# A change to a kernel

A Trainium2 kernel in raw Bass. Each change is traced through the code before it is run; then its result is given, and at the end why.

## The inputs

From the reference program:

~~~python
kernel_name = 'mk_prb_d1_jaxref_r8_2b400a'
_drawn_inputs = setup_inputs
def setup_inputs(seed: int=0):
    np.random.seed(seed)
    _w = jnp.asarray
    def _L0_attn_setup():
        import jax, jax.numpy as jnp
        import numpy as np
        B, S, D, H, F = (4, 1024, 128, 16, 64)
        DK = D // H
        EPS = 1e-06
        def _heads(x, W, b):
            y = jnp.einsum('bsd,de->bse', x, W) + b
            return y.reshape(x.shape[0], x.shape[1], H, DK).transpose(0, 2, 1, 3)
        key = jax.random.key(seed)
        ks = jax.random.split(key, 6)
        scale = 1.0 / np.sqrt(D)
        x = jax.random.normal(ks[0], (B, S, D), dtype=jnp.float32)
        Wq = jax.random.normal(ks[1], (D, D), dtype=jnp.float32) * scale
        Wk = jax.random.normal(ks[2], (D, D), dtype=jnp.float32) * scale
        Wv = jax.random.normal(ks[3], (D, D), dtype=jnp.float32) * scale
        Wo = jax.random.normal(ks[4], (D, D), dtype=jnp.float32) * scale
        rw = jax.random.normal(ks[5], (H, DK, F), dtype=jnp.float32) / np.sqrt(DK)
        zb = jnp.zeros((D,), dtype=jnp.float32)
        return {'x': x, 'Wq': Wq, 'bq': zb, 'Wk': Wk, 'bk': zb, 'Wv': Wv, 'bv': zb, 'Wo': Wo, 'bo': zb, 'rw': rw}
    _L0_attn_in = _L0_attn_setup()
    def _L0_ffn_setup():
        import jax, jax.numpy as jnp
        import numpy as np
        E, H, I = (8, 128, 512)
        B, S = (4, 256)
        key = jax.random.key(seed)
        k0, k1, k2, k3 = jax.random.split(key, 4)
        s = 0.02
        return {'hidden_states': jax.random.normal(k0, (B, S, H), dtype=jnp.float32), 'w1': jax.random.normal(k1, (E, H, I), dtype=jnp.float32) * s, 'b1': jnp.zeros((E, I), dtype=jnp.float32), 'w2': jax.random.normal(k2, (E, I, H), dtype=jnp.float32) * s, 'b2': jnp.zeros((E, H), dtype=jnp.float32), 'wr': jax.random.normal(k3, (H, E), dtype=jnp.float32) * s, 'br': jnp.zeros((E,), dtype=jnp.float32)}
    _L0_ffn_in = _L0_ffn_setup()
    _d = {'L0_attn_x': _L0_attn_in['x'], 'L0_attn_Wq': _L0_attn_in['Wq'], 'L0_attn_bq': _L0_attn_in['bq'], 'L0_attn_Wk': _L0_attn_in['Wk'], 'L0_attn_bk': _L0_attn_in['bk'], 'L0_attn_Wv': _L0_attn_in['Wv'], 'L0_attn_bv': _L0_attn_in['bv'], 'L0_attn_Wo': _L0_attn_in['Wo'], 'L0_attn_bo': _L0_attn_in['bo'], 'L0_attn_rw': _L0_attn_in['rw'], 'L0_ffn_w1': _L0_ffn_in['w1'], 'L0_ffn_b1': _L0_ffn_in['b1'], 'L0_ffn_w2': _L0_ffn_in['w2'], 'L0_ffn_b2': _L0_ffn_in['b2'], 'L0_ffn_wr': _L0_ffn_in['wr'], 'L0_ffn_br': _L0_ffn_in['br']}
    _x0 = _d['L0_attn_x']
    _d['L0_attn_x'] = jax.random.normal(jax.random.fold_in(jax.random.key(seed), 1), (16, 256, 128), dtype=_x0.dtype)
    del _x0
    return _d
def setup_inputs(seed=0):
    import zlib
    import numpy as np
    out = dict(_drawn_inputs(seed))
    spreads = {'L0_attn_bq': (0.0, 0.8),
     'L0_attn_bk': (0.0, 0.8),
     'L0_attn_bv': (0.0, 0.1),
     'L0_attn_bo': (0.0, 0.1),
     'L0_ffn_b1': (0.0, 0.636),
     'L0_ffn_b2': (0.0, 0.1),
     'L0_ffn_br': (0.0, 0.1)}
    factors = {}
    for name, (base, spread) in spreads.items():
        noise = np.random.default_rng([zlib.crc32(name.encode()), seed]).standard_normal(out[name].shape)
        drawn = base * np.exp(spread * noise) if base else spread * noise
        out[name] = jnp.asarray(drawn.astype(out[name].dtype))
    for name, factor in factors.items():
        out[name] = (out[name] * factor).astype(out[name].dtype)
    return out
~~~

## The kernel

This version passes the check below. Parts that the changes do not touch are left out, as marked.

~~~python
from contextlib import ExitStack
import concourse.bass as bass
from concourse import mybir
F32 = mybir.dt.float32
F32R = mybir.dt.float32r
BF16 = mybir.dt.bfloat16
I32 = mybir.dt.int32
ALU = mybir.AluOpType
ACT = mybir.ActivationFunctionType
AX = mybir.AxisListType
P = 128
D = 128
NBATCH, S = 16, 256
K = S // P
TILES = NBATCH * K
ROWS = NBATCH * S
H, DK, F = 16, 8, 64
G = 4
GH = H // G
GD = GH * DK
NC = H * F // P
HD = D // NC
TB = 2 * HD
E, I = 8, 512
IB = I // P
SLOTS = TILES + E - 1
XW = D + 2
CB = 2
CT = CB * K
CN = CB * S
CHUNKS = NBATCH // CB
VW = D + E
RT = 8
AHEAD = 16
PARTS = [(0, 2), (2, 8), (8, AHEAD)]
FIRST_MOVES = 4
KF_MOVES = {i: 1 for i in range(FIRST_MOVES, 14)} | {14: 2}
QF_MOVES = {i: 2 for i in range(FIRST_MOVES, 14)}
# ... lines 39 to 50 stand in the diff
def build(nc, x, Wq, bq, Wk, bk, Wv, bv, Wo, bo, rw, w1, b1, w2, b2, wr, br, out):
    ctx = ExitStack()
    with ctx:
        def sb(name, shape, dt):
            return ctx.enter_context(nc.sbuf_tensor(name, shape, dt))
        def sem(name):
            return ctx.enter_context(nc.semaphore(name))
        def strided(ap, dims):
            return bass.AP(ap.tensor, ap.offset, [list(ap.ap[0])] + [list(d) for d in dims])
        sorted_x = nc.dram_tensor("sorted_x", [SLOTS * P, XW], F32, kind="Internal").ap()
        w1x = nc.dram_tensor("w1x", [E * P, WX], F32, kind="Internal").ap()
        ident = sb("ident", [P, P], F32)
        before = sb("before", [P, P], BF16)
# ... lines 64 to 68 left out
        wo_sb = sb("wo_sb", [P, D], F32)
# ... lines 70 to 77 left out
        ln_eps = sb("ln_eps", [P, 1], F32)
        bias_vro = sb("bias_vro", [P, VW + D], F32)
        bias_v, bias_r, bias_o = bias_vro[:, 0:D], bias_vro[:, D:VW], bias_vro[:, VW:VW + D]
        b2_all = sb("b2_all", [P, E * D], F32)
        b1_in = sb("b1_in", [E * IB, P], F32)
        b1_T = sb("b1_T", [P, E * IB], F32)
        w2_sb = sb("w2_sb", [P, E * IB * D], F32)
        x_all = sb("x_all", [P, NBATCH, K * D], F32)
        rows_all = sb("rows_all", [P, TILES, XW], F32)
        xnT = [sb(f"xnT{n}", [P, CN], F32) for n in range(2)]
        q_all = sb("q_all", [P, NBATCH * S], F32)
        k_all = sb("k_all", [P, NBATCH * S], F32)
        v_all = sb("v_all", [P, TILES, VW], F32)
        logits = v_all[:, :, D:VW]
        v_ones = [sb(f"v_ones{n}", [P, K, NC, 2 * HD], F32) for n in range(2)]
# ... lines 93 to 97 left out
        q_feat = [sb(f"q_feat{n}", [P, NC, S], F32) for n in range(2)]
# ... lines 99 to 101 left out
        ka = [sb(f"ka{n}", [P, S], F32) for n in range(2)]
        pk = [sb(f"pk{n}", [P, S // TB, 2, TB], F32) for n in range(2)]
        pk_tok = sb("pk_tok", [P, 2 * S // TB, TB], F32)
        inv_den = sb("inv_den", [P, 2 * S // TB, 2], F32)
        attn_tok = sb("attn_tok", [P, S], F32)
        attn_T = [sb(f"attn_T{n}", [P, S], F32) for n in range(2)]
        warm = sb("warm", [P, 1], F32)
# ... lines 109 to 126 left out
        slot_no_i = sb("slot_no_i", [P, SLOTS], I32)
        slot_no = sb("slot_no", [P, SLOTS], F32)
        passed = sb("passed", [P, SLOTS, E], F32)
        expert_f = sb("expert_f", [P, SLOTS], F32)
        expert_no = sb("expert_no", [P, SLOTS], I32)
# ... lines 132 to 138 left out
        w1_slot = [sb(f"w1_slot{u}", [P, WX], F32) for u in range(W1_RING)]
# ... lines 140 to 143 left out
        feat = [ctx.enter_context(nc.psum_tensor(f"feat{n}", [P, 1024], F32)) for n in range(2)]
        kv_ps_t = ctx.enter_context(nc.psum_tensor("kv_bank", [P, 512], F32))
        kt_ps_t = ctx.enter_context(nc.psum_tensor("kt_bank", [P, 512], F32))
        o_ps_t = ctx.enter_context(nc.psum_tensor("o_bank", [P, 512], F32))
        w_ps_t = ctx.enter_context(nc.psum_tensor("w_bank", [P, 512], F32))
        xnT_bank = [kv_ps_t[:, :], kt_ps_t[:, :]]
        q_bank = [feat[n][:, 0:CN] for n in range(2)]
        k_bank = [feat[n][:, CN:2 * CN] for n in range(2)]
        v_bank = [t[:, 0:K * VW].rearrange("p (k n) -> p k n", k=K) for t in (o_ps_t, w_ps_t)]
        rank_bank = w_ps_t[:, 0:E * TILES].rearrange("p (e t) -> p e t", e=E)
# ... lines 154 to 159 stand in the diff
        y_bank = [o_ps_t[:, 0:D], kt_ps_t[:, 0:D]]
        zeroed = sem("zeroed")
        ones_made = sem("ones_made")
        eps_ready = sem("eps_ready")
        consts_ready = sem("consts_ready")
        rank_ready = sem("rank_ready")
        mask_ready = sem("mask_ready")
        bits_ready = sem("bits_ready")
        pool_step = sem("pool_step")
        x_in = [sem(f"x_in{c}") for c in range(CHUNKS)]
        wts_in, wo_in, rw_in = sem("wts_in"), sem("wo_in"), sem("rw_in")
        vro_in, b2_in = sem("vro_in"), sem("b2_in")
        b1_loaded, b1_ready, w1x_in = sem("b1_loaded"), sem("b1_ready"), sem("w1x_in")
        w2_in, filled = sem("w2_in"), sem("filled")
        stats_ready, mv_ready, std_ready, rstd_ready = sem("stats_ready"), sem("mv_ready"), sem("std_ready"), sem("rstd_ready")
        xn_ready, xn_dve = sem("xn_ready"), sem("xn_dve")
# ... lines 176 to 187 left out
        kv_ready, bias_ready, ka_ready, pk_ready = sem("kv_ready"), sem("bias_ready"), sem("ka_ready"), sem("pk_ready")
        pk_turned, inv_ready, tok_scaled, tok_ready = sem("pk_turned"), sem("inv_ready"), sem("tok_scaled"), sem("tok_ready")
# ... lines 190 to 192 left out
        w1_in = [sem(f"w1_in{u}") for u in range(W1_RING)]
# ... lines 194 to 201 left out
        def due(eng, s, n):
            if n > 0:
                eng.wait_ge(s, n)
# ... lines 205 to 207 left out
                    if lo <= j < hi:
                        eng.wait_ge(x_part_in[n], 16)
            else:
                eng.wait_ge(slot_in[j % SLOT_RING], 16 * (j // SLOT_RING))
        block = ctx.enter_context(nc.Block(no_gpsimd_drain=True))
        @block.sync
        def _(sp):
# ... lines 215 to 220 stand in the diff
            load_x(1)
            sp.dma_start(wvr_sb[:, 0:D], Wv).then_inc(wts_in, 16)
            sp.dma_start(wvr_sb[:, D:VW], wr).then_inc(wts_in, 16)
            sp.dma_start(bq_col[:, :], bq.rearrange("(p a) -> p a", a=1)).then_inc(wts_in, 16)
            sp.dma_start(bk_col[:, :], bk.rearrange("(p a) -> p a", a=1)).then_inc(wts_in, 16)
            load_x(2)
            for c in range(3, CHUNKS):
                load_x(c)
# ... lines 229 to 234 stand in the diff
            sp.dma_start(w1x[:, 0:I], w1.rearrange("e p n -> (e p) n")).then_inc(w1x_in, 16)
            sp.dma_start(w2_sb[:, :].rearrange("p (e a d) -> p e a d", e=E, a=IB),
                         w2.rearrange("e (a p) d -> p e a d", p=P)).then_inc(w2_in, 16)
            sp.wait_ge(b1_ready, 1)
            sp.dma_start(w1x[:, I:WX].rearrange("(e p) a -> p e a", p=P),
                         b1_T[:, :].rearrange("p (e a) -> p e a", a=IB)).then_inc(w1x_in, 16)
            w1_reg = [sp.alloc_register(f"w1_of{n}") for n in range(2)]
            def load_w1(j):
                sp.reg_load(w1_reg[j % 2], expert_no[0:1, j:j + 1])
                e = sp.snap(w1_reg[j % 2], min_val=0, max_val=E - 1)
                due(sp, hid_ps, j - W1_RING + 1)
                due(sp, hid_ready, IB * (j - W1_RING + 1))
                sp.dma_start(w1_slot[j % W1_RING][:, :], w1x[bass.ds(e * P, P), :]).then_inc(w1_in[j % W1_RING], 16)
            def store_res(b):
                sp.wait_ge(r_ready, b + 1)
                sp.dma_start(out_b[b], res[b % R_RING][:, :]).then_inc(r_stored[b % R_RING], 16)
            def load_x_part(n):
                lo, hi = PARTS[n]
                sp.dma_start(slots_all[:, lo:hi, :], sorted_x[lo * P:hi * P, :].rearrange("(j p) w -> p j w", p=P)) \
                    .then_inc(x_part_in[n], 16)
            def load_slot(j):
                u = j % SLOT_RING
                sp.wait_ge(y_out[(j - SLOT_RING) % Y_RING], 16 * ((j - SLOT_RING) // Y_RING + 1))
                sp.dma_start(slot_rows[u][:, :], sorted_x[j * P:(j + 1) * P, :]).then_inc(slot_in[u], 16)
            for b in range(NBATCH - 6):
                store_res(b)
            sp.wait_ge(w1x_in, 32)
            sp.wait_ge(placed, 3)
            for j in range(W1_RING):
                load_w1(j)
            sp.wait_ge(x_moved, 16 * TILES)
            load_x_part(0)
            load_x_part(1)
            store_res(NBATCH - 6)
# ... lines 269 to 278 stand in the diff
        @block.gpsimd
        def _(pool):
            steps = [0]
            def then(ins):
                steps[0] += 1
                ins.then_inc(pool_step, 1)
                pool.wait_ge(pool_step, steps[0])
            pool.memset(ln_eps[:, :], LN_EPS).then_inc(eps_ready, 1)
            then(pool.memset(ident[:, :], 0.0))
            pool.affine_select(out=ident[:, :], in_=ident[:, :], compare_op=ALU.not_equal, fill=1.0, base=0,
                               pattern=[[-1, P]], channel_multiplier=1).then_inc(consts_ready, 1)
            pool.memset(ones_b[:, :], 1.0).then_inc(consts_ready, 1)
            pool.iota(row_i[:, :], [[0, 1]], base=0, channel_multiplier=1).then_inc(mask_ready, 1)
            def normalise(c):
                pool.wait_ge(rstd_ready, c + 1)
                for t in range(c * CT, c * CT + NORM[c]):
# ... lines 295 to 301 stand in the diff
                normalise(c)
            pool.memset(ones_f[:, :], 1.0).then_inc(ones_made, 1)
            for c in range(4, CHUNKS):
                normalise(c)
            then(pool.memset(before[:, :], 1.0))
            pool.affine_select(out=before[:, :], in_=before[:, :], compare_op=ALU.is_gt, fill=0.0, base=0,
                               pattern=[[1, P]], channel_multiplier=-1).then_inc(mask_ready, 1)
# ... lines 309 to 314 left out
            then(pool.iota(slot_no_i[:, :], [[1, SLOTS]], base=0, channel_multiplier=0))
            pool.tensor_copy(slot_no[:, :], slot_no_i[:, :]).then_inc(mask_ready, 1)
            pool.iota(rows_all[:, :, D + 1:XW].bitcast(I32), [[K * P, NBATCH], [1, K]], base=0, channel_multiplier=K) \
                .then_inc(mask_ready, 1)
            def out_bias(b):
                pool.wait_ge(kv_ready, 2 * (b + 1))
                due(pool, pk_ready, 2 * (b - 1))
                pool.tensor_scalar(o_bias[b % 2][:, :], kv_sum[b % 2][:, :], EPS, den_eps[:, 0:1], ALU.mult, ALU.add) \
                    .then_inc(bias_ready, 1)
            def spread_v(b):
                pool.wait_ge(v_saved, b + 1)
                due(pool, kv_ps, b - 1)
                pool.tensor_tensor(v_ones[b % 2][:, :, :, 0:HD],
                                   v_all[:, K * b:K * (b + 1), 0:D].rearrange("p k (c d) -> p k c d", d=HD),
                                   strided(bias_v, [(0, K), (HD, NC), (1, HD)]), ALU.add).then_inc(v_spread, 1)
            def add_out_bias(b):
                pool.tensor_tensor(x_all[:, b, :], x_all[:, b, :], strided(bias_o, [(0, K), (1, D)]), ALU.add).then_inc(x_biased, 1)
            def move(t):
                pool.indirect_dma_start(sorted_x, bass.IndirectOffsetOnAxis(ap=place_i[:, t:t + 1], axis=0),
                                        rows_all[:, t, :], None).then_inc(x_moved, 16)
            pool.wait_ge(vro_in, 16 * 3)
            spread_v(0)
            pool.wait_ge(xn_dve, CHUNKS)
# ... lines 338 to 343 left out
            for i in range(NBATCH):
# ... lines 345 to 350 left out
                if i + 1 < NBATCH:
# ... lines 352 to 356 left out
                if i < FIRST_MOVES:
                    for b in range(NBATCH // FIRST_MOVES * i, NBATCH // FIRST_MOVES * (i + 1)):
                        add_out_bias(b)
            out_bias(NBATCH - 1)
            def put(j):
                pool.wait_ge(y_ready, j + 1)
                pool.indirect_dma_start(out_rows, bass.IndirectOffsetOnAxis(ap=slot_rows[j % SLOT_RING][:, D + 1:XW].bitcast(I32), axis=0),
                                        y_sb[j % Y_RING], None, bounds_check=ROWS - 1, oob_is_err=False,
                                        compute_op=ALU.add) \
                    .then_inc(y_out[j % Y_RING], 16)
            for u in range(R_RING):
                pool.wait_ge(r_stored[u], 16 * NBATCH // R_RING)
            for j in range(SLOTS):
                put(j)
            for u in range(Y_RING):
                pool.wait_ge(y_out[u], 16 * ((SLOTS - 1 - u) // Y_RING + 1))
# ... lines 373 to 390 stand in the diff
                        n = K * h + k
# ... lines 392 to 404 stand in the diff
                due(pe, q_dve, b)
                for k in range(K):
                    for g in range(G):
                        r = slice(GD * g, GD * (g + 1))
                        at = (g % 2) * 512 + k * GH * F
                        ins = pe.matmul(feat[g // 2][:, at:at + GH * F], k_all[r, b * S + k * P:b * S + (k + 1) * P],
                                        rw_bd[r, :], start=True, stop=True)
                ins.then_inc(kf_ps, 1)
            def q_features(b):
                pe.wait_ge(k_act, b + 1)
                pe.wait_ge(k_dve, b + 1)
                for half in range(2):
                    for g in range(G):
                        r = slice(GD * g, GD * (g + 1))
                        at = (g % 2) * 512 + half * S
                        ins = pe.matmul(feat[g // 2][:, at:at + S], rw_bd[r, half * P:(half + 1) * P],
                                        q_all[r, b * S:(b + 1) * S], start=True, stop=True)
                ins.then_inc(qf_ps, 1)
            def key_values(b):
                s = b % 2
                due(pe, kv_ready, 2 * b)
                pe.wait_ge(v_spread, b + 1)
                for par in range(2):
                    for k in range(K):
                        for j in range(G):
                            ins = pe.matmul(kv_bank[GD * j:GD * (j + 1), par, :], v_ones[s][:, k, 2 * j + par, :],
                                            k_feat[s][:, j * 2 * K + k * 2 + par, :], start=(k == 0), stop=(k == K - 1))
                ins.then_inc(kv_ps, 1)
            def turn(i):
                due(pe, ka_ready, i - 1)
                pe.wait_ge(kv_ready, 2 * i)
                for par in range(2):
                    ins = pe.transpose(kt_bank[:, par * P:(par + 1) * P], kv_T[(i - 1) % 2][:, par, :], ident[:, :])
                ins.then_inc(turn_ps, 1)
            def outputs(b):
                s = b % 2
# ... lines 441 to 450 stand in the diff
            def out_project(b):
                pe.wait_ge(tok_ready, b + 1)
                due(pe, r_ready, b)
                for k in range(K):
                    ins = pe.matmul(wo_bank[:, k * D:(k + 1) * D], attn_T[b % 2][:, k * P:(k + 1) * P], wo_sb[:, :],
                                    start=True, stop=True)
                ins.then_inc(wo_ps, 1)
            pe.wait_ge(rw_in, 16 * H)
            pe.wait_ge(qk_saved, 2 * CHUNKS)
            for i in range(NBATCH):
                k_features(i)
                if i == 1:
                    pe.wait_ge(spread, 2)
                    pe.wait_ge(mask_ready, 9)
                    pe.wait_ge(v_saved, 2 * CHUNKS)
                    pe.matmul(rank_bank, before[:, :], onehot[:, :, :], start=True, stop=False)
                    pe.matmul(rank_bank, ones_b[:, :], earlier[:, :, :], start=False, stop=True)
                    pe.matmul(count_bank, ones_b[:, :], strided(upto[:, 0, TILES - 1:TILES], [(TILES, E)]),
                              start=True, stop=True).then_inc(counted, 1)
                    pe.wait_ge(b1_loaded, 16)
# ... lines 471 to 484 stand in the diff
                pe.reg_load(expert_reg[j % REGS], expert_no[0:1, j:j + 1])
            def expert_in(j):
                return pe.snap(expert_reg[j % REGS], min_val=0, max_val=E - 1)
            def turn_slot(j):
                rows_in(pe, j)
                due(pe, xsT_ready, j - 1)
                pe.transpose(xsT_bank[j % 2], slot_rows[j % SLOT_RING][:, 0:D], ident[:, :]).then_inc(xsT_ps, 1)
            def up(j):
                bank = hid_bank[j % HID]
                pe.wait_ge(w1_in[j % W1_RING], 16 * (j // W1_RING + 1))
                pe.wait_ge(xsT_ready, j + 1)
                due(pe, hid_ready, IB * (j - HID + 1))
                for a in range(IB):
                    ins = pe.matmul(bank[:, a * P:(a + 1) * P], w1_slot[j % W1_RING][:, a * P:(a + 1) * P], xsT[j % X_RING][:, :],
                                    start=True, stop=True)
                ins.then_inc(hid_ps, 1)
            def down(j):
                u, bank = j % H_RING, y_bank[j % 2]
                e = expert_in(j)
                pe.wait_ge(hid_ready, IB * (j + 1))
                due(pe, y_ready, j - 1)
                for a in range(IB):
                    ins = pe.matmul(bank, hidden_T[u][:, a * P:(a + 1) * P], w2_sb[:, bass.ds(e * IB * D + a * D, D)],
                                    start=(a == 0), stop=(a == IB - 1))
                ins.then_inc(y_ps, 1)
            pe.wait_ge(placed, 3)
# ... lines 511 to 532 stand in the diff
                up(j)
                read_expert(j - 1)
                if j + 2 < SLOTS:
                    turn_slot(j + 2)
                down(j - 2)
            read_expert(SLOTS - 1)
            down(SLOTS - 2)
            down(SLOTS - 1)
        @block.scalar
# ... lines 542 to 549 stand in the diff
                act.activation(std[:, t], meanvar[:, t, 1], ACT.Sqrt, bias=ln_eps[:, 0:1]).then_inc(std_ready, 1)
            def save_xnT(c):
                act.wait_ge(xnT_ps, c + 1)
                due(act, v_ps, 2 * c - 2)
                act.activation(xnT[c % 2][:, :], xnT_bank[c % 2], ACT.Copy).then_inc(xnT_ready, 1)
            def save_qk(c, n):
                bank, bias, dst = ((q_bank, bq_col, q_all), (k_bank, bk_col, k_all))[n]
                act.wait_ge(qk_ps, 2 * c + n + 1)
                act.activation(dst[:, c * CN:(c + 1) * CN], bank[c % 2], ACT.Identity, bias=bias[:, 0:1]).then_inc(qk_saved, 1)
            def save_v(c, h):
                act.wait_ge(v_ps, 2 * c + h + 1)
                at = K * (CB * c + h)
# ... lines 562 to 588 stand in the diff
                due(act, kv_ps, b - 1)
                act.activation(k_feat[s][:, 0:2 * GH, 0:P], feat[0][:, :].rearrange("p (c n) -> p c n", n=P), ACT.Relu) \
                    .then_inc(k_act, 1)
            def q_relu(b):
# ... lines 593 to 607 stand in the diff
                due(act, o_ps, i - 2)
                act.activation(ka[i % 2][:, :], kt_bank[:, 0:S], ACT.Copy).then_inc(ka_ready, 1)
            act.wait_ge(mask_ready, 9)
            for i in range(NBATCH):
                k_relu(i)
                if i == 1:
                    act.wait_ge(gate_in, 1)
# ... lines 615 to 623 stand in the diff
                for a in range(IB):
# ... lines 625 to 632 stand in the diff
            gelu(2)
            for j in range(3, SLOTS):
                gelu(j)
        @block.vector
        def _(dve):
            dve.memset(rw_bd[:, :], 0.0).then_inc(zeroed, 1)
            def row_stats(c):
                dve.wait_ge(x_in[c], 16)
                for t in range(c * CT, (c + 1) * CT):
                    ins = dve.bn_stats(stats[:, t, :], x_all[:, t // K, (t % K) * D:(t % K + 1) * D])
                ins.then_inc(stats_ready, 1)
                dve.wait_ge(stats_ready, c + 1)
                for t in range(c * CT, (c + 1) * CT):
                    ins = dve.bn_aggr(meanvar[:, t, :], stats[:, t, :])
                ins.then_inc(mv_ready, 1)
            def row_scale(c):
                dve.wait_ge(std_ready, c + 1)
                t = slice(c * CT, (c + 1) * CT)
                dve.reciprocal(rstd[:, t], std[:, t]).then_inc(rstd_ready, 1)
            steps = [0]
            def then(ins):
                steps[0] += 1
                ins.then_inc(route, 1)
                dve.wait_ge(route, steps[0])
            def find_top(n):
                dve.wait_ge(v_saved, (n + 1) * RT // K)
                if n == 0:
                    dve.wait_ge(vro_in, 16 * 3)
                then(dve.tensor_tensor(logits[:, n * RT:(n + 1) * RT, :], logits[:, n * RT:(n + 1) * RT, :],
                                       strided(bias_r, [(0, RT), (1, E)]), ALU.add))
                for t in range(n * RT, (n + 1) * RT):
                    ins = dve.max(top8[:, t, :], logits[:, t, :])
                steps[0] += 1
                ins.then_inc(route, 1)
# ... lines 667 to 677 left out
            def normalise(c):
                dve.wait_ge(rstd_ready, c + 1)
                for t in range(c * CT + NORM[c], (c + 1) * CT):
                    ins = dve.tensor_scalar(rows_all[:, t, 0:D], x_all[:, t // K, (t % K) * D:(t % K + 1) * D],
                                            meanvar[:, t, 0:1], rstd[:, t:t + 1], ALU.subtract, ALU.mult)
                ins.then_inc(xn_dve, 1)
            dve.wait_ge(mask_ready, 1)
            then(dve.tensor_scalar(bit_i[:, 0:1], row_i[:, :], 3, 1, ALU.arith_shift_right, ALU.bitwise_and))
            then(dve.tensor_scalar(bit_i[:, 1:2], row_i[:, :], 4, 1, ALU.arith_shift_right, ALU.bitwise_and))
            then(dve.tensor_copy(bit_f[:, :], bit_i[:, :]))
# ... lines 688 to 702 stand in the diff
                        pick(c // 2)
            def scan_rows():
                flat = lambda m: m[:, :, :].rearrange("p e t -> p (e t)")
                then(dve.tensor_tensor_scan(flat(upto), flat(keep), flat(onehot), 0.0, ALU.mult, ALU.add))
            def list_earlier():
                dve.tensor_tensor(earlier[:, :, :], upto[:, :, :], onehot[:, :, :], ALU.subtract).then_inc(spread, 2)
                dve.tensor_tensor(gate_d[:, :], top8[:, :, 1], top8[:, :, 0], ALU.subtract).then_inc(gate_in, 1)
# ... lines 710 to 729 left out
            def compare_slots():
                dve.tensor_tensor(passed[:, :, :], strided(slot_no[:, 0:1], [(1, SLOTS), (0, E)]),
                                  strided(tiles_upto[:, 0:1], [(0, SLOTS), (1, E)]), ALU.is_ge).then_inc(slots_compared, 1)
# ... lines 733 to 736 left out
            def k_relu(b):
                s = b % 2
                dve.wait_ge(kf_ps, b + 1)
                due(dve, kv_ps, b - 1)
                dve.tensor_scalar(k_feat[s][:, 2 * GH:4 * GH, 0:P], feat[1][:, :].rearrange("p (c n) -> p c n", n=P),
                                  0.0, None, ALU.max).then_inc(k_dve, 1)
            def q_relu(b):
# ... lines 744 to 750 stand in the diff
                dve.wait_ge(x_biased, b + 1)
# ... lines 752 to 771 stand in the diff
                due(dve, turn_ps, b - 1)
                due(dve, bias_ready, b - 1)
                for par in range(2):
                    dve.scalar_tensor_tensor(out=kv_T[s][:, par, :], in0=kv_bank[:, par, 0:P],
                                             scalar=kv_bank[:, par, P:P + 1], in1=head_mask[:, :],
                                             op0=ALU.add, op1=ALU.mult,
                                             accum_out=kv_sum[s][:, par:par + 1]).then_inc(kv_ready, 1)
# ... lines 779 to 808 stand in the diff
                dve.tensor_copy(xsT[j % X_RING][:, :], xsT_bank[j % 2]).then_inc(xsT_ready, 1)
            b2_reg = [dve.alloc_register(f"b2_of{n}") for n in range(2)]
            def gate_b2(j):
                dve.reg_load(b2_reg[j % 2], expert_no[0:1, j:j + 1])
                e = dve.snap(b2_reg[j % 2], min_val=0, max_val=E - 1)
                rows_in(dve, j)
                dve.tensor_scalar(gated_b2[j % 2][:, :], b2_all[:, bass.ds(e * D, D)], slot_rows[j % SLOT_RING][:, D:D + 1], None,
                                  ALU.mult).then_inc(b2_gated, 1)
            def finish_y(j):
                dve.wait_ge(y_ps, j + 1)
                dve.wait_ge(b2_gated, j + 1)
                due(dve, y_out[j % Y_RING], 16 * (j // Y_RING))
                dve.scalar_tensor_tensor(out=y_sb[j % Y_RING], in0=y_bank[j % 2],
# ... lines 822 to 835 stand in the diff
            finish_y(0)
            for j in range(3, SLOTS):
                if j + 2 < SLOTS:
                    save_xsT(j + 2)
                gate_b2(j - 2)
                finish_y(j - 2)
            for j in range(SLOTS - 2, SLOTS):
                gate_b2(j)
                finish_y(j)
_NAMES = ["x", "Wq", "bq", "Wk", "bk", "Wv", "bv", "Wo", "bo", "rw", "w1", "b1", "w2", "b2", "wr", "br"]
def kernel(L0_attn_x, L0_attn_Wq, L0_attn_bq, L0_attn_Wk, L0_attn_bk, L0_attn_Wv, L0_attn_bv, L0_attn_Wo, L0_attn_bo,
# ... lines 847 to 858 left out
    out = nc.dram_tensor("out", [NBATCH, S, D], F32, kind="ExternalOutput").ap()
# ... lines 860 to 862 left out
~~~

## The check

Each version is built for the chip and then run in the instruction-level simulator with its race detector on. The run must end, and the outputs must be finite and agree with the reference within bounds. A version can fail by a data race, a semaphore race, a deadlock, NaN or inf, wrong values, a read of memory that it has not written, or a refusal by the build. The simulator fills memory that was never written with NaN and refuses most reads of bytes that still belong to an earlier tile.

## Change 1, to the kernel above

~~~diff
--- before.py
+++ after.py
@@ -39,12 +39,12 @@
 SLOT_RING = AHEAD
 Y_RING = 16
 R_RING = 4
-W1_RING = 4
+W1_RING = 6
 X_RING = 4
 H_RING = 4
 HID = 3
 REGS = 3
-NORM = [2] + [3] * (CHUNKS - 1)
+NORM = [0, 2, 2] + [3] * (CHUNKS - 3)
 WX = I + IB
 LN_EPS = 1e-5
 EPS = 1e-6
@@ -154,6 +154,7 @@
         count_bank = w_ps_t[:, E * TILES:E * TILES + E]
         kv_bank = kv_ps_t[:, 0:2 * (P + 1)].rearrange("p (a n) -> p a n", a=2)
         o_bank, kt_bank, wo_bank = o_ps_t[:, :], kt_ps_t[:, :], w_ps_t[:, 0:K * D]
+        last_bank = feat[0][:, 512:1024]
         b1_bank = w_ps_t[:, 512 - E * IB:512]
         hid_bank = [feat[0][:, 0:I], feat[0][:, I:2 * I], feat[1][:, 0:I]]
         xsT_bank = [feat[1][:, I:I + P], kv_ps_t[:, 0:P]]
@@ -215,6 +216,8 @@
             def load_x(c):
                 sp.dma_start(x_all[:, CB * c:CB * (c + 1), :],
                              x_b[CB * c:CB * (c + 1)].rearrange("b p n -> p b n")).then_inc(x_in[c], 16)
+            def every_row(v):
+                return bass.AP(v.tensor, v.offset, [[0, P]] + [list(d) for d in v.ap])
             load_x(0)
             sp.dma_start(wq_sb[:, :], Wq).then_inc(wts_in, 16)
             sp.dma_start(wk_sb[:, :], Wk).then_inc(wts_in, 16)
@@ -229,6 +232,12 @@
             sp.wait_ge(zeroed, 1)
             for h in range(H):
                 sp.dma_start(rw_bd[h * DK:(h + 1) * DK, (h % GH) * F:(h % GH + 1) * F], rw[h]).then_inc(rw_in, 16)
+            sp.dma_start(bias_v, every_row(bv)).then_inc(vro_in, 16)
+            sp.dma_start(bias_r, every_row(br)).then_inc(vro_in, 16)
+            sp.dma_start(bias_o, every_row(bo)).then_inc(vro_in, 16)
+            sp.dma_start(b1_in[:, :], b1.rearrange("e (a n) -> (e a) n", n=P)).then_inc(b1_loaded, 16)
+            sp.dma_start(b2_all[:, :], every_row(b2.rearrange("e d -> (e d)"))).then_inc(b2_in, 16)
+            sp.dma_start(wo_sb[:, :], Wo).then_inc(wo_in, 16)
             sp.wait_ge(ones_made, 1)
             sp.dma_start(sorted_x.rearrange("(j p) w -> p j w", p=P),
                          strided(ones_f[:, :], [(0, SLOTS), (1, XW)])).then_inc(filled, 16)
@@ -269,10 +278,8 @@
             load_x_part(2)
             for b in range(NBATCH - 5, NBATCH - 1):
                 store_res(b)
-            load_w1(W1_RING)
-            load_w1(W1_RING + 1)
             store_res(NBATCH - 1)
-            for j in range(W1_RING + 2, SLOTS):
+            for j in range(W1_RING, SLOTS):
                 load_w1(j)
                 if j + 2 >= AHEAD and j + 2 < SLOTS:
                     load_slot(j + 2)
@@ -295,7 +302,6 @@
                     ins = pool.tensor_scalar(rows_all[:, t, 0:D], x_all[:, t // K, (t % K) * D:(t % K + 1) * D],
                                              meanvar[:, t, 0:1], rstd[:, t:t + 1], ALU.subtract, ALU.mult)
                 ins.then_inc(xn_ready, 1)
-            normalise(0)
             then(pool.iota(rank_i[:, :, :], [[0, RT], [-1, E]], base=E, channel_multiplier=0))
             pool.tensor_copy(rank_w[:, :, :], rank_i[:, :, :]).then_inc(rank_ready, 1)
             for c in range(1, 4):
@@ -373,18 +379,20 @@
         @block.tensor
         def _(pe):
             def turn_rows(c):
-                pe.wait_ge(xn_ready, c + 1)
+                due(pe, xn_ready, c)
                 pe.wait_ge(xn_dve, c + 1)
                 due(pe, xnT_ready, c - 1)
                 for n in range(CT):
                     ins = pe.transpose(xnT_bank[c % 2][:, n * P:(n + 1) * P], rows_all[:, c * CT + n, 0:D], ident[:, :])
                 ins.then_inc(xnT_ps, 1)
-            def project(c):
+            def project_qk(c):
                 s = c % 2
                 pe.wait_ge(xnT_ready, c + 1)
                 due(pe, qk_saved, 2 * c - 2)
                 pe.matmul(q_bank[s], wq_sb[:, :], xnT[s][:, :], start=True, stop=True).then_inc(qk_ps, 1)
                 pe.matmul(k_bank[s], wk_sb[:, :], xnT[s][:, :], start=True, stop=True).then_inc(qk_ps, 1)
+            def project_v(c):
+                s = c % 2
                 for h in range(CB):
                     due(pe, v_saved, 2 * c - 1 + h)
                     for k in range(K):
@@ -392,13 +400,22 @@
                         ins = pe.matmul(v_bank[h][:, k, :], xnT[s][:, n * P:(n + 1) * P], wvr_sb[:, :],
                                         start=True, stop=True)
                     ins.then_inc(v_ps, 1)
+            def keep_warm(n):
+                for t in range(n):
+                    pe.transpose(xnT_bank[1][:, (t % CT) * P:(t % CT + 1) * P], ident[:, :], ident[:, :])
             pe.wait_ge(consts_ready, 2)
+            keep_warm(20)
             turn_rows(0)
+            keep_warm(4)
             pe.wait_ge(wts_in, 16 * 6)
             for c in range(CHUNKS):
+                if c == 0:
+                    project_qk(c)
                 if c + 1 < CHUNKS:
                     turn_rows(c + 1)
-                project(c)
+                if c > 0:
+                    project_qk(c)
+                project_v(c)
             def k_features(b):
                 s = b % 2
                 due(pe, q_act, b)
@@ -441,10 +458,12 @@
                 pe.wait_ge(ka_ready, b + 1)
                 pe.wait_ge(q_act, b + 1)
                 pe.wait_ge(q_dve, b + 1)
-                due(pe, pk_ready, 2 * b)
+                if b < NBATCH - 1:
+                    due(pe, pk_ready, 2 * b)
+                bank = o_bank if b < NBATCH - 1 else last_bank
                 for par in range(2):
                     for j in range(G):
-                        ins = pe.matmul(o_bank[GD * j:GD * (j + 1), par * S:(par + 1) * S],
+                        ins = pe.matmul(bank[GD * j:GD * (j + 1), par * S:(par + 1) * S],
                                         ka[(b + 1) % 2][:, par * P + GD * j:par * P + GD * (j + 1)],
                                         q_feat[s][:, 2 * j + par, :], start=True, stop=True)
                 ins.then_inc(o_ps, 1)
@@ -471,14 +490,14 @@
                     pe.transpose(b1_bank, b1_in[:, :], ident[0:E * IB, 0:E * IB]).then_inc(counted, 1)
                 if i >= 2:
                     outputs(i - 2)
+                if i >= 1:
+                    turn(i)
+                q_features(i)
                 if i == 3:
                     pe.wait_ge(placed, 1)
                     pe.wait_ge(wo_in, 16)
                 if i >= 3:
                     out_project(i - 3)
-                q_features(i)
-                if i >= 1:
-                    turn(i)
                 key_values(i)
             expert_reg = [pe.alloc_register(f"expert{n}") for n in range(REGS)]
             def read_expert(j):
@@ -511,22 +530,22 @@
             pe.wait_ge(w2_in, 16)
             pe.wait_ge(q_act, NBATCH)
             pe.wait_ge(q_dve, NBATCH)
-            turn_slot(0)
             outputs(14)
             turn(16)
+            out_project(13)
+            turn_slot(0)
+            outputs(15)
             turn_slot(1)
-            out_project(13)
-            outputs(15)
             up(0)
             out_project(14)
             turn_slot(2)
+            pe.wait_ge(pk_ready, 2 * NBATCH)
             up(1)
             out_project(15)
             turn_slot(3)
             up(2)
             read_expert(0)
             turn_slot(4)
-            pe.wait_ge(pk_ready, 2 * NBATCH)
             down(0)
             read_expert(1)
             for j in range(3, SLOTS):
@@ -542,8 +561,6 @@
         def _(act):
             act.wait_ge(eps_ready, 1)
             act.activation(warm[:, :], ln_eps[:, :], ACT.Sqrt)
-            def every_row(v):
-                return bass.AP(v.tensor, v.offset, [[0, P]] + [list(d) for d in v.ap])
             def deviation(c):
                 act.wait_ge(mv_ready, c + 1)
                 t = slice(c * CT, (c + 1) * CT)
@@ -562,27 +579,25 @@
                 act.activation(v_all[:, at:at + K, :], v_bank[h], ACT.Copy) \
                     .then_inc(v_saved, 1)
             deviation(0)
+            save_xnT(0)
             deviation(1)
-            act.dma_start(bias_v, every_row(bv)).then_inc(vro_in, 16)
-            act.dma_start(bias_r, every_row(br)).then_inc(vro_in, 16)
-            act.dma_start(bias_o, every_row(bo)).then_inc(vro_in, 16)
-            act.dma_start(b1_in[:, :], b1.rearrange("e (a n) -> (e a) n", n=P)).then_inc(b1_loaded, 16)
-            act.dma_start(b2_all[:, :], every_row(b2.rearrange("e d -> (e d)"))).then_inc(b2_in, 16)
-            act.dma_start(wo_sb[:, :], Wo).then_inc(wo_in, 16)
             deviation(2)
             act.wait_ge(wts_in, 16 * 6)
-            save_xnT(0)
             for c in range(CHUNKS):
+                if c == 0:
+                    save_qk(c, 0)
                 if c + 1 < CHUNKS:
                     save_xnT(c + 1)
-                save_qk(c, 0)
+                if c > 0:
+                    save_qk(c, 0)
                 save_qk(c, 1)
-                if c == CHUNKS - 3:
-                    act.activation(warm[:, :], ln_eps[:, :], ACT.Exp)
+                if c == 0:
+                    deviation(3)
                 for h in range(CB):
                     save_v(c, h)
-                if c + 3 < CHUNKS:
-                    deviation(c + 3)
+                if c + 4 < CHUNKS:
+                    deviation(c + 4)
+            act.activation(warm[:, :], ln_eps[:, :], ACT.Exp)
             def k_relu(b):
                 s = b % 2
                 act.wait_ge(kf_ps, b + 1)
@@ -593,15 +608,17 @@
                 s = b % 2
                 act.wait_ge(qf_ps, b + 1)
                 due(act, o_ps, b - 1)
-                act.activation(q_feat[s][:, 0:NC // 2, :].rearrange("p c n -> p (c n)"), feat[0][:, :], ACT.Relu) \
+                act.activation(q_feat[s][:, 0:NC // 2, :].rearrange("p c n -> p (c n)"), feat[0][:, :], ACT.Relu)
+                act.activation(q_feat[s][:, NC // 2:3 * NC // 4, :].rearrange("p c n -> p (c n)"), feat[1][:, 0:512], ACT.Relu) \
                     .then_inc(q_act, 1)
             def save_outputs(b):
                 s = b % 2
                 act.wait_ge(o_ps, b + 1)
                 act.wait_ge(bias_ready, b + 1)
                 due(act, pk_turned, b - 1)
+                bank = o_bank if b < NBATCH - 1 else last_bank
                 for par in range(2):
-                    act.activation(pk[s][:, :, par, :], o_bank[:, par * S:(par + 1) * S].rearrange("p (t r) -> p t r", r=TB), ACT.Identity,
+                    act.activation(pk[s][:, :, par, :], bank[:, par * S:(par + 1) * S].rearrange("p (t r) -> p t r", r=TB), ACT.Identity,
                                    bias=o_bias[s][:, par:par + 1]).then_inc(pk_ready, 1)
             def save_turned(i):
                 act.wait_ge(turn_ps, i)
@@ -615,9 +632,9 @@
                     act.activation(gate_e[:, :], gate_d[:, :], ACT.Exp).then_inc(gate_exp, 1)
                 if i >= 2:
                     save_outputs(i - 2)
-                q_relu(i)
                 if i >= 1:
                     save_turned(i)
+                q_relu(i)
             def gelu(j):
                 act.wait_ge(hid_ps, j + 1)
                 due(act, y_ps, j - H_RING + 1)
@@ -625,8 +642,8 @@
                     act.activation(hidden_T[j % H_RING][:, a * P:(a + 1) * P], hid_bank[j % HID][:, a * P:(a + 1) * P], ACT.Gelu,
                                    bias=w1_slot[j % W1_RING][:, I + a:I + a + 1]).then_inc(hid_ready, 1)
             act.activation(warm[:, :], ln_eps[:, :], ACT.Gelu)
+            save_turned(16)
             save_outputs(14)
-            save_turned(16)
             save_outputs(15)
             gelu(0)
             gelu(1)
@@ -688,15 +705,15 @@
             then(dve.tensor_copy(head_mask[:, F:P], strided(bit_f[:, 0:1], [(0, F)])))
             then(dve.tensor_scalar(head_mask[:, 0:F], head_mask[:, F:P], -1.0, 1.0, ALU.mult, ALU.add))
             dve.tensor_scalar(den_eps[:, :], bit_f[:, 1:2], EPS, None, ALU.mult).then_inc(bits_ready, 1)
-            for c in range(3):
+            for c in range(4):
                 row_stats(c)
                 row_scale(c)
                 normalise(c)
             for c in range(CHUNKS):
-                if c + 3 < CHUNKS:
-                    row_stats(c + 3)
-                    row_scale(c + 3)
-                    normalise(c + 3)
+                if c + 4 < CHUNKS:
+                    row_stats(c + 4)
+                    row_scale(c + 4)
+                    normalise(c + 4)
                 if c % 2 == 1:
                     find_top(c // 2)
                     if c + 1 < CHUNKS:
@@ -744,7 +761,7 @@
                 s = b % 2
                 dve.wait_ge(qf_ps, b + 1)
                 due(dve, o_ps, b - 1)
-                dve.tensor_scalar(q_feat[s][:, NC // 2:NC, :].rearrange("p c n -> p (c n)"), feat[1][:, :],
+                dve.tensor_scalar(q_feat[s][:, 3 * NC // 4:NC, :].rearrange("p c n -> p (c n)"), feat[1][:, 512:1024],
                                   0.0, None, ALU.max).then_inc(q_dve, 1)
             def residual(b):
                 dve.wait_ge(wo_ps, b + 1)
@@ -752,20 +769,20 @@
                 due(dve, r_stored[b % R_RING], 16 * (b // R_RING))
                 dve.tensor_tensor(res[b % R_RING][:, :].rearrange("p (k d) -> p k d", k=K), wo_bank.rearrange("p (k d) -> p k d", k=K),
                                   x_all[:, b, :].rearrange("p (k d) -> p k d", k=K), ALU.add).then_inc(r_ready, 1)
-            def token_rows(b):
-                s = b % 2
+            def turn_tokens(b):
                 dve.wait_ge(pk_ready, 2 * (b + 1))
                 dve.transpose(pk_tok[:, :, :].rearrange("p n r -> p (n r)"),
-                              pk[s][:, :, :, :].rearrange("p t a r -> p (t a r)")).then_inc(pk_turned, 1)
+                              pk[b % 2][:, :, :, :].rearrange("p t a r -> p (t a r)")).then_inc(pk_turned, 1)
                 dve.wait_ge(pk_turned, b + 1)
                 dve.reciprocal(inv_den[:, :, :], strided(pk_tok[:, 0, HD:HD + 1], [(TB, 2 * S // TB), (DK, 2)])).then_inc(inv_ready, 1)
+            def scale_tokens(b):
                 dve.wait_ge(inv_ready, b + 1)
                 dve.tensor_tensor(strided(attn_tok[:, 0:1], [(HD, 2 * S // TB), (DK, 2), (1, DK)]),
                                   strided(pk_tok[:, 0, 0:1], [(TB, 2 * S // TB), (DK, 2), (1, DK)]),
                                   strided(inv_den[:, 0, 0:1], [(2, 2 * S // TB), (1, 2), (0, DK)]), ALU.mult).then_inc(tok_scaled, 1)
                 dve.wait_ge(tok_scaled, b + 1)
                 due(dve, wo_ps, b - 1)
-                dve.transpose(attn_T[s][:, :], attn_tok[:, :]).then_inc(tok_ready, 1)
+                dve.transpose(attn_T[b % 2][:, :], attn_tok[:, :]).then_inc(tok_ready, 1)
             def mask_kv(b):
                 s = b % 2
                 dve.wait_ge(kv_ps, b + 1)
@@ -779,30 +796,30 @@
             dve.wait_ge(mask_ready, 9)
             for i in range(NBATCH):
                 k_relu(i)
-                if i >= 1:
-                    mask_kv(i - 1)
+                if i >= 2:
+                    turn_tokens(i - 2)
                 if i == 0:
                     pick(CHUNKS // 2 - 1)
                     scan_rows()
                 q_relu(i)
                 if i == 0:
                     list_earlier()
+                if i >= 2:
+                    scale_tokens(i - 2)
+                if i >= 4:
+                    residual(i - 4)
+                mask_kv(i)
                 if i == 1:
                     count_slots()
                     find_first()
-                if i >= 2:
-                    token_rows(i - 2)
                 if i == 2:
                     place_rows()
-                if i >= 3:
-                    residual(i - 3)
                 if i == 3:
                     place_gates()
                 if i == 4:
                     compare_slots()
                 if i == 5:
                     name_experts()
-            mask_kv(NBATCH - 1)
             def save_xsT(j):
                 dve.wait_ge(xsT_ps, j + 1)
                 due(dve, hid_ps, j - X_RING + 1)
@@ -822,14 +839,17 @@
                                          scalar=slot_rows[j % SLOT_RING][:, D:D + 1], in1=gated_b2[j % 2][:, :],
                                          op0=ALU.mult, op1=ALU.add).then_inc(y_ready, 1)
             dve.wait_ge(b2_in, 16)
+            residual(12)
+            residual(13)
             save_xsT(0)
+            turn_tokens(14)
+            scale_tokens(14)
             save_xsT(1)
-            token_rows(14)
-            residual(13)
-            token_rows(15)
+            turn_tokens(15)
+            scale_tokens(15)
             residual(14)
+            residual(15)
             save_xsT(2)
-            residual(15)
             save_xsT(3)
             save_xsT(4)
             gate_b2(0)
~~~

### Trace

1. Hunks in order.
 - W1_RING goes 4→6 (`w1_slot`, `w1_in`). NORM becomes [0,2,2,3,3,3,3,3].
 - New `last_bank` = feat[0] columns 512:1024.
 - `every_row` and six DMAs (vro_in, b1_loaded, b2_in, wo_in) move from ACT to SP.
 - SP folds the loads of w1 into one loop from W1_RING.
 - Pool drops `normalise(0)`.
 - PE: `due(pe, xn_ready, c)`, split projection, `keep_warm` into the kt bank.
 - `outputs(15)` and `save_outputs(15)` use last_bank.
 - The PE, ACT and DVE loops are reordered. q_relu moves feat[1][:, 0:512] to ACT.
 - DVE: four chunks ahead, token_rows split, residual one trip later, mask_kv(i) inside trip i. Tails are reordered.

2. Chunk split. Does NORM[0]=0 break a count? Pool now raises xn_ready for c=1..7, so chunk c gives count c. `due(pe, xn_ready, c)` asks 0 for c=0, 1 for c=1, 7 for c=7. For c=0 DVE writes tiles 0..3 of `rows_all`, and `xn_dve` 1 covers them. An empty Pool loop, whose `ins` would be unset, is avoided because `normalise(0)` is not called. NORM has 1+2+5=8 entries. No printed wait asks xn_ready for 8.

3. Start-up order. ACT runs deviation(0), save_xnT(0), deviation(1). save_xnT(0) needs turn_rows(0), which needs DVE normalise(0), which needs std_ready 1 from deviation(0). No loop. DVE's row_scale(3) needs deviation(3), which sits after save_qk(0,1). Before it, save_xnT(1) needs xn_dve 2 and xn_ready 1, both made earlier, and save_qk(0,0) needs project_qk(0), which PE issues before turn_rows(1). At c=0 DVE stops in row_scale(4) until deviation(4), the end of ACT trip 0; save_v(0,h) there needs only project_v(0). Middle trip c=3: turn_rows(4) needs normalise(4), fed by deviation(4) in trip 0. Deviations issued are 0,1,2,3, then 4..7 for c=0..3: all eight. find_top(n) waits v_saved 4(n+1), reached in ACT trip 2n+1.

4. PSUM at start-up. Can `keep_warm` collide? It writes kt_ps_t; save_xnT(0) reads kv_ps_t. The first kt reader is save_xnT(1), after xnT_ps 2, and turn_rows(1) overwrites the same columns later on PE. The PSUM page says matmuls complete in program order. `ident` is covered by `consts_ready` 2. xnT[0] is rewritten by save_xnT(2) after `due(act, v_ps, 2)`, that is both halves of project_v(0); the q and k matmuls come before those on PE.

5. Moved DMAs. SP issues them after `zeroed` and before `wait_ge(ones_made, 1)`. zeroed is DVE's first instruction. vro_in is only waited at 48, b1_loaded at 16, wo_in at 16, b2_in at 16. Each count is the full total, so no partial count is trusted. `every_row` is defined in SP's own body. Waits tied to the removed ACT block: none.

6. w1 ring. load_w1(6) reuses slot 0 after `hid_ps` 1 and `hid_ready` 4; gelu(0) reads the bias column and raises the fourth hid_ready, so both readers are done. up(j) asks 16*(j//6+1). Loads 0..5 need no wait. The loop 6..38 is the same range as before, and load_slot still covers 16..38. Growth is 2×516×4 = 4128 bytes per partition; several tensors are in left-out lines and some buffers are views, so a total cannot be formed.

7. q_relu split. q_features puts g=2 in feat[1] columns 0:512, halves c=4,5; ACT writes q_feat 4:6 from there. DVE writes 6:8 from 512:1024, a separate bank. `q_act` is on the second activation only. ACT is strict FIFO, and the second ends after the first, so the count covers both. k_features(i) waits both q_act i and q_dve i.

8. Main loop. Could the new order form a cycle? Trip i on PE: k_features, outputs(i-2), turn(i), q_features, out_project(i-3), key_values(i).
 - turn(i) asks kv_ready 2i, from mask_kv(i-1), now the end of DVE trip i-1, fed by key_values(i-1).
 - ACT's save_turned(i) precedes q_relu(i), matching turn before q_features.
 - DVE's turn_tokens(i-2) needs save_outputs(i-2), fed by outputs(i-2) already issued.
 - out_project(i-3) asks tok_ready i-2 (scale_tokens(i-3), trip i-1) and r_ready i-3 (residual(i-4)), which DVE reaches after q_relu(i), fed by q_features(i), issued before.
 - mask_kv(i) asks bias_ready i-1, from out_bias(i-2). Pool's loop lines are left out, so that position cannot be read; the call after the loop is out_bias(15).

 Trip i=1: rank matmuls wait `spread` 2, from list_earlier in DVE trip 0; mask_kv(0) comes after it and needs only key_values(0). Trip 3: `placed` 1 comes after mask_kv(2), fed by PE trip 2.

9. Buffers of the split. pk_tok and inv_den are read in scale_tokens(b), and DVE waits tok_scaled b+1 before the next turn_tokens. attn_T[b%2] is guarded by wo_ps b-1, meaning out_project(b-2) is done. kv_T is guarded by turn_ps b-1 and kv_bank by `kv_ready` 2b in key_values.

10. Tail banks. Does outputs(15) overwrite live data? last_bank was last read by ACT's q_relu(15); `pe.wait_ge(q_act, NBATCH)` precedes. up(1) writes the same columns through hid_bank[1]; the moved `pe.wait_ge(pk_ready, 2 * NBATCH)` stands before up(1), and save_outputs(15) supplies 32. up(0) uses the other bank of feat[0]. down(0) writes o_bank after the same wait, so save_outputs(14) has read it. kt_bank for down(1) was read by save_turned(16), earlier on ACT. turn_slot(1) uses kv_ps_t after turn(16)'s kv_ready 32.

11. Tail progress. save_turned(16) asks o_ps 14 and turn_ps 16; outputs(14) asks ka_ready 15 and pk_ready 28, both from the loop. DVE: residual(12) needs out_project(12) of trip 15; residual(13) needs out_project(13), which needs r_ready 13 from residual(12). turn_slot(0), save_xsT(0), outputs(15), save_outputs(14) and (15) then follow. residual(14) needs out_project(14), which asks tok_ready 15, and r_stored[2]=48 from store_res(10), issued after x_moved. out_project(15) asks tok_ready 16 and r_ready 15; DVE has done scale_tokens(15) and residual(14). residual(15) then frees save_xsT(2), which up(2) needs after out_project(15). SP's store_res(15) precedes load_w1(6), but slots 0..5 are already requested. The order is acyclic.

12. Weighing. No fault follows from the printed lines. The riskiest access is outputs(15) into last_bank shared with up(1), closed by the pk_ready wait at 32. Remaining doubt lies in the unseen Pool lines and the unsummed space. The forecast is that the version passes.

Verdict before the run: it passes the check (chance of passing: 85 in 100).

### Result

The version passed the check.

## Why change 1 passed

A near version deadlocked:

~~~text
DeadlockException: Deadlock detected!
simulate(): machine quiescent with 16 timeline(s) still parked — deadlock:
  Core 0: PE waits for DVE, DVE waits for PE.
  Core 0: PE is stuck at I-2180 (Matmult, kernel.py:474): r_ready (Sem166) is 12 and must be >= 13. DVE I-5115 (TensorTensor, kernel.py:770) would add 1, but comes 2 instructions after I-5111, where DVE is stuck; 3 more instructions would add to it.
  Core 0: DVE is stuck at I-5111 (TensorCopy, kernel.py:826): xsT_ps (Sem196) is 0 and must be >= 1. PE I-2183 (Matmult, kernel.py:510) would add 1, but comes 2 instructions after I-2180, where PE is stuck; 38 more instructions would add to it.
[cut]
~~~

From that version to this one:

~~~diff
--- before.py
+++ after.py
@@ -539,12 +539,12 @@
             up(0)
             out_project(14)
+            turn_slot(2)
+            pe.wait_ge(pk_ready, 2 * NBATCH)
+            up(1)
             out_project(15)
-            turn_slot(2)
-            up(1)
             turn_slot(3)
             up(2)
             read_expert(0)
             turn_slot(4)
-            pe.wait_ge(pk_ready, 2 * NBATCH)
             down(0)
             read_expert(1)
@@ -840,14 +840,14 @@
                                          op0=ALU.mult, op1=ALU.add).then_inc(y_ready, 1)
             dve.wait_ge(b2_in, 16)
+            residual(12)
+            residual(13)
             save_xsT(0)
-            residual(12)
             turn_tokens(14)
             scale_tokens(14)
-            residual(13)
+            save_xsT(1)
             turn_tokens(15)
             scale_tokens(15)
             residual(14)
             residual(15)
-            save_xsT(1)
             save_xsT(2)
             save_xsT(3)
~~~

The near version broke in the tail, where PE and DVE wait on each other in program order. PE now runs `out_project(13)` before `turn_slot(0)`. `out_project(13)` asks `due(pe, r_ready, b)` with b = 13, and the thirteenth increment comes from `residual(12)`. So DVE must run `residual(12)` before `save_xsT(0)`, whose `dve.wait_ge(xsT_ps, j + 1)` needs `turn_slot(0)`. The changed code does this: `residual(12)`, `residual(13)`, then `save_xsT(0)`.

The near version put `save_xsT(0)` ahead of `residual(12)`. Its message shows that cycle: PE stuck at I-2180 with `r_ready` at 12 and 13 needed, DVE stuck at I-5111 with `xsT_ps` at 0 and 1 needed. I-5115, which would raise `r_ready`, follows I-5111, and I-2183, which would raise `xsT_ps`, follows I-2180. The three further `r_ready` increments are `residual(13)` to `residual(15)`; the 38 further `xsT_ps` increments are the other slots of 39.

The rule comes from the code and the message: each engine here meets its waits in program order, so a producer must not stand behind a wait that depends on its own consumer.

The trace in hindsight. The forecast was right. Step 11 decided it: "residual(13) needs out_project(13), which needs r_ready 13 from residual(12)", followed by `turn_slot(0)` and `save_xsT(0)`. That is the place of the near version's cycle, which the DVE order here avoids. Recounting `r_stored[2]` 48, `pk_ready` 28 and 32, 4128 bytes and the loop 6..38 agrees with the code.

Step 8's "now the end of DVE trip i-1" is loose: in DVE trips 1 to 5 calls such as `count_slots()` follow `mask_kv`, which leaves the order it argues from unchanged. Step 12 ranked `last_bank` as the riskiest access; the near run failed on tail order instead, which step 11 had covered.

Step 8 rested on left-out lines for Pool's `out_bias` positions and for where `placed` is raised; step 6 could not sum the space. The pass settles both doubts for the build and the simulator. A chip run is not run.

To carry over. When a PE tail is reordered so that a matmul waiting for a DVE result precedes another PE instruction, check that DVE issues that result before any wait on the later PE instruction; write both orders side by side with their semaphore counts.
